# A change to a kernel

A Trainium2 kernel in raw Bass. Each change is traced through the code before it is run; then its result is given, and at the end why.

## The inputs

From the reference program:

~~~python
kernel_name = 'mk_lm_tower_d2_tok_ids256_r4_7c9a2e'
~~~

The reference program's inputs, by name, type and shape:

~~~text
x: int32 [64, 256]
L0_tok_emb_table: float32 [256, 64]
L0_tok_W1: float32 [64, 128]
L0_tok_b1: float32 [64]
L0_tok_W2: float32 [64, 64]
L0_tok_b2: float32 [64]
L0_tok_gamma: float32 [64]
L0_tok_beta: float32 [64]
L0_attn_x_mix: float32 [6, 64]
L0_attn_W_r: float32 [64, 64]
L0_attn_W_k: float32 [64, 64]
L0_attn_W_v: float32 [64, 64]
L0_attn_W_o: float32 [64, 64]
L0_attn_A_w: float32 [64, 64]
L0_attn_B_w: float32 [64, 64]
L0_attn_b_w: float32 [64]
L0_attn_A_a: float32 [64, 64]
L0_attn_B_a: float32 [64, 64]
L0_attn_b_a: float32 [64]
L0_attn_A_g: float32 [64, 128]
L0_attn_B_g: float32 [128, 64]
L0_attn_k_k: float32 [64]
L0_attn_k_a: float32 [64]
L0_attn_r_k: float32 [64]
L0_attn_gn_w: float32 [64]
L0_attn_gn_b: float32 [64]
L0_ffn_gamma: float32 [64]
L0_ffn_beta: float32 [64]
L0_ffn_Wr: float32 [64, 8]
L0_ffn_br: float32 [8]
L0_ffn_W1: float32 [8, 64, 128]
L0_ffn_b1: float32 [8, 128]
L0_ffn_W2: float32 [8, 128, 64]
L0_ffn_b2: float32 [8, 64]
L1_attn_qkv_w: float32 [64, 192]
L1_attn_qkv_b: float32 [192]
L1_attn_proj_w: float32 [64, 64]
L1_attn_proj_b: float32 [64]
L1_ffn_W_gat: float32 [64, 16]
L1_ffn_att_src: float32 [4, 4]
L1_ffn_att_dst: float32 [4, 4]
L1_ffn_b_gat: float32 [16]
L1_ffn_ln_gamma: float32 [16]
L1_ffn_ln_beta: float32 [16]
L1_ffn_W1: float32 [4, 64, 128]
L1_ffn_b1: float32 [4, 128]
L1_ffn_W2: float32 [4, 128, 64]
L1_ffn_b2: float32 [4, 64]
L1_ffn_edge_index: int32 [2, 262144]
~~~

## The kernel

This version passes the check below. Parts that the changes do not touch are left out, as marked.

~~~python
from contextlib import ExitStack
import numpy as np
import concourse.bass as bass
from concourse import mybir
ALU=mybir.AluOpType; ACT=mybir.ActivationFunctionType; AX=mybir.AxisListType
F32=mybir.dt.float32; I32=mybir.dt.int32; U32=mybir.dt.uint32; BF16=mybir.dt.bfloat16
P=128; D=64; M=16384; NT=M//P; EPS=1e-5
HALVES=[(0,slice(0,D)),(1,slice(D,P))]
GI=16
AI=32
T=256; C=64; NC=T//C; LANES=2; ITERS=64//2//LANES
DECAY=-0.6065306597126334
PE_STEPS="xg h0 proj glin vtok zz ss BKt At gtk bon G1 G2 L p2 x2 p4 x4 p8 x8 EE MKV E2 Z0 Z1 W W1T Sp0 O0 U1 Sp1 O1 U2 Sp2 O2 U3 O3 yT wo".split()
ACT_STEPS="h0s xs V th za sgt tw ta sq e1 e2 e3 lnk rn BKs Ats gts bons p2s p4s p8s EEs MKVs E2s Z0s W1Ts S1 S2 S3 Os osq lnv rstd yTs".split()
DVE_STEPS="oneh sg w cs cm a kq ssm kn A R b0 B t1 kp K rk g1 g2 l o d1 d2 d4 d8 Z1 W U1 U2 U3 mu oc var on gw gb bv ob og h".split()
# ... lines 16 to 19 left out
NE=262144; EC=NE//P
# ... lines 21 to 24 left out
ROW=24
# ... lines 26 to 29 left out
        self.ps=banks; self.pe=pe; self.act=act; self.dve=dve; self.first=first
# ... lines 31 to 33 left out
def network():
    steps=[("x",1<<b,1<<lv if lv<LOC else 0) for lv in range(1,LOC+1) for b in range(lv-1,-1,-1)]
    for j in range(1,XL+1):
        steps+=[("sign",j,0),("move",2*j-1,0)]+[("x",16<<b,0) for b in range(j-1,-1,-1)]
        steps+=[("move",2*j,0)]+[("x",1<<b,0) for b in range(LOC-1,-1,-1)]
    return steps
def prog(nc, x, embT_d, w1T_d, tb1_d, w2T_d, rows_d, proj_d, wv_d, ag_d, lora_d, bg_d, wo_d, cols_d,
         gam_d, wr_d, br_d, w1_d, b1_d, w2_d, b2_d, qkv_d, proj1_d, wg_d, att_d, lw1_d, lb1_d, lw2_d, lb2_d, fin_d, edges, out):
    with ExitStack() as ctx:
        sb=lambda n,s,d=F32: ctx.enter_context(nc.sbuf_tensor(n,s,d))
        pt=lambda n,s,d=F32: ctx.enter_context(nc.psum_tensor(n,s,d))
        sem=lambda n: ctx.enter_context(nc.semaphore(n))
# ... lines 46 to 52 stand in the diff
        def bump(off,end):
            at=[off]
            def take(shape,dt=F32):
                n=int(np.prod(shape)); n=n if dt!=BF16 else (n+1)//2
                v=arena[:,at[0]:at[0]+n]; at[0]+=n
                assert at[0]<=end,(at[0],end)
                if dt!=F32: v=v.bitcast(dt)
                if len(shape)==2: v=v.rearrange("p (a b) -> p a b",b=shape[1])
                if len(shape)==3: v=v.rearrange("p (a b c) -> p a b c",b=shape[1],c=shape[2])
                return v
            take.at=at
            return take
# ... lines 65 to 67 left out
        thr=sb("node_thresholds",[P,NT],I32); frow=sb("row_firsts_all",[P,P]); piv=sb("pivots",[P,RC//64]); prevk=sb("previous_row_last",[P,1])
        r1=sb("search_a",[P,NT]); r2=sb("search_b",[P,NT]); r3=sb("search_c",[P,NT]); idx1=sb("pivot_row_idx",[P,NT],I32); idx2=sb("key_block_idx",[P,NT],I32)
        endp=sb("end_pos",[P,NT]); startp=sb("start_pos",[P,NT]); none_=sb("no_edges",[P,NT]); sidx=sb("start_idx",[P,NT],I32); eidx=sb("end_idx",[P,NT],I32)
        zrow=sb("zero_word",[1,1]); rowk=sb("row_flags",[P,8]); rowi=sb("row_ints",[P,8],I32); fidx=sb("first_end_idx",[P,1],I32); didx=sb("first_dst_idx",[P,1],I32)
        sorting=bump(S0,TOTAL); K=[sorting([RC]),sorting([RC])]
        late=bump(A0,C0); gidx=late([RC],I32); cont=late([RC]); neg=late([RC]); nodeG=late([NT,ROW]); esf=late([NT,4])
        rowx=late([3,20]); crow=late([2,20]); fixr=late([ROW]); fixw=late([2,4]); dst0=late([ROW]); cT=late([5,P]); cM=late([P+1]); cS=late([P+1]); zfill=bump(11400,C0)([512])
        land2=bump(D0,TOTAL)([NT,32]); land3=bump(A0,C0)([NT,64]); same=bump(3*RC,C0)([RC])
        strm=bump(C0,D0); adx=strm([RC,4]); rch=strm([NB*CW,ROW]).rearrange("p (s c) f -> p s c f",s=NB)
        ee=strm([CW,4]); mm_=strm([CW+1,4]); xe=strm([2*CW,4]).rearrange("p (k c) f -> p k c f",k=2); carry=strm([2,ROW])
        s_ld=sem("edges_loaded"); s_const=sem("constants_ready"); s_v=sem("dve_step"); s_key=sem("keys_ready")
        s_sd=sem("sort_block_ready"); s_st=sem("sort_block_stored"); s_sl=sem("sort_block_loaded")
        s_ks=sem("keys_stored"); s_fr=sem("row_firsts_loaded"); s_i2=sem("search_indices_ready"); s_l2=sem("pivots_gathered"); s_l3=sem("blocks_gathered")
        s_eps=sem("end_positions_ready"); s_ep=sem("end_positions_stored"); s_epl=sem("start_positions_loaded"); s_zf=sem("zeros_for_terms_ready"); s_zs=sem("terms_zeroed")
        s_gi=sem("gather_indices_ready"); s_ads=sem("dst_terms_scattered"); s_adl=sem("dst_terms_loaded"); s_d0=sem("first_dst_gathered")
        s_gat=[sem(f"gathered_{k}") for k in range(NB)]; s_sum=sem("sums_ready"); s_sst=[sem(f"sums_stored_{k}") for k in range(NB)]
        s_xa=sem("exp_arguments_ready"); s_xd=sem("exp_done"); s_ct=sem("carry_ready"); s_cp=sem("carry_transposed"); s_ca=sem("carry_exp_arguments"); s_ce=sem("carry_exp_done")
        s_fg=sem("first_ends_gathered"); s_fw2=sem("first_ends_ready"); s_fs=sem("first_ends_scattered"); s_eg=[sem(f"ends_gathered_{g}") for g in range(NT//32)]
        s_na=sem("node_exp_arguments"); s_ne=sem("node_exp_done")
        front=bump(A0,S0)
# ... lines 88 to 93 left out
        tab=front([2,2*D]); tm=front([2,D]); tst=front([4])
        embT=front([256])[0:D]; w1T=front([D])[0:D]; w2T=front([D])[0:D]; tb1=front([1])[0:D]; hT=front([256])[0:D]
# ... lines 96 to 99 left out
        s_tv=sem("table_variance")
        early=bump(front.at[0],S0); dst_i=early([EC],I32); src_i=early([EC],I32)
        L=[]
        for l in range(LANES):
            B=Lane(PS[4*l:4*l+4],sem(f"pe_step_{l}"),sem(f"act_step_{l}"),sem(f"dve_step_{l}"),1); L.append(B)
            B.ld=sem(f"tokens_loaded_{l}"); B.tk=front([512],I32)
            B.oneh=front([2,512]); B.x=front([257]); B.h0=front([4,D]); B.th=front([T]); B.za=front([T])
            B.sg=front([2,T]); B.w=front([T]); B.a=front([T]); B.cs=front([T]); B.e1=front([T])
            B.e2=front([T]); B.e3=front([T]); B.kq=front([T]); B.kp=front([T])
# ... lines 109 to 115 left out
        s_w=sem("weights_loaded"); s_c=sem("masks_ready"); s_cb=sem("masks_copied"); s_prep=sem("weights_ready");
        s_t=sem("table_matmul"); s_ta=sem("table_act"); s_tt=sem("table_ready"); s_out=sem("out_stored"); s_z=sem("zeros_ready"); s_g=sem("pool_chain")
        col=lambda n: cols[:,COLS.index(n):COLS.index(n)+1]
        STEPS=dict(pe=PE_STEPS,act=ACT_STEPS,dve=DVE_STEPS)
        def mk(eng,me):
            def wait(l,i,*names):
                for e,st,sm in (("pe",PE_STEPS,L[l].pe),("act",ACT_STEPS,L[l].act),("dve",DVE_STEPS,L[l].dve)):
                    at=[st.index(nm.split(":")[1]) for nm in names if nm.split(":")[0]==e]
                    if at: eng.wait_ge(sm,i*len(st)+max(at)+(2 if e=="dve" else 1))
                if me=="pe": nc.tensor.ldweights(zero_b[:,:],tile_position=(0,0))
            return wait
        def c4(t): return t.rearrange("p (c t) -> p c t",c=4)
# ... lines 128 to 134 stand in the diff
        iot=sb("iota8",[P,8]); iot_i=sb("iota8_i",[P,8],I32); mk_i=sb("mask_iota",[P,2],I32); mkf=sb("mask_iota_f",[P,2])
        eps=sb("eps",[P,1])
        xn=bump(C0,D0)([NT,D])
        sq=bump(C0+8192,D0)([NT,D])
        lst=sb("ln_stat",[P,4,NT])
        s_la=sem("norm_to_act"); s_lb=sem("norm_from_act"); s_lc=sem("norm_log")
        def lanes(pref,n,banks,first=0):
            return [Lane(PS[l*banks:(l+1)*banks],sem(f"{pref}_pe_{l}"),sem(f"{pref}_act_{l}"),sem(f"{pref}_dve_{l}"),first) for l in range(n)]
        big=bump(A0,C0); xTa=big([NT//2,P])
        take=bump(C0+8192,D0)
        GC=NT//2; lgs=take([GC,8]); t8=take([GC,8]); q0=take([GC,8]); q1=take([GC,8]); lg2=take([GC,8])
        m1=take([GC]); m2=take([GC]); i1=take([GC]); dd0=take([GC]); w12=take([2,GC]); iom=take([8])
        wfa=take([NT+4,8]); gT=take([8,512])
# ... lines 148 to 158 stand in the diff
            B.PT=take([4,P]); B.mx=take([8]); B.rs=take([8]); B.o=take([D]); B.oT=take([P])
        GL=lanes("gat",2,4,first=1); take=bump(C0+8192,D0)
        for B in GL:
            B.xs=take([4,D]); B.xT=take([512]); B.tm=take([4,16])
        YL=lanes("ffn1",2,4,first=1); take=bump(D0,D0+5130)
        for B in YL:
            B.xT=take([512]); B.hT=take([2,512]); B.ys=take([2,512])
        s_xst=[sem("xT_stored_0"),sem("xT_stored_1")]; s_tst=[sem("table_stored_0"),sem("table_stored_1")]
        s_xld=[sem("xT_loaded_0"),sem("xT_loaded_1")]; s_yst=[[sem(f"y{q}_stored_{l}") for l in range(2)] for q in range(2)]
        s_fw=sem("layer0_weights_loaded"); s_w2=sem("layer1_weights_loaded"); s_one=sem("ones_rows_ready")
        def need(eng,B,steps,i,*names,gate=False):
            for e,sm in (("pe",B.pe),("act",B.act),("dve",B.dve)):
# ... lines 171 to 178 left out
        GT=32; NG=NT//GT
        fa_=bump(C0,C0+8192)
# ... lines 181 to 186 left out
        ends=bump(C0+8192+NB*CW*ROW+2048,D0)([NT,ROW])
        fy=bump(S0,TOTAL); yb=[fy([8,4*D]),fy([8,4*D])]
        s_th=sem("gate_difference_ready"); s_tw=sem("gate_tanh_ready"); s_yl=[sem("y_loaded_0"),sem("y_loaded_1")]; s_yu=sem("y_used"); s_fn=sem("tokens_ready"); s_fv=sem("final_variance"); s_fl=sem("final_log"); s_fr2=sem("final_rstd")
        s_fin=sem("final_rows_loaded"); s_ya=sem("y_added")
# ... lines 191 to 193 left out
        sums3=sums_d.rearrange("(p c) f -> p c f",p=P)
        x4=xTd.rearrange("(n p) t -> p n t",p=D); y4=yd.rearrange("(n p) (q f) -> p n q f",p=P,q=2)
        @block.sync
        def _(sp):
# ... lines 198 to 201 left out
            for q,(d,s) in enumerate([(embT[:,:],embT_d),(w1T[:,:],w1T_d),(w2T[:,:],w2T_d),(tb1[:,:],tb1_d),(rows[:,:,:],rows_d),
# ... lines 203 to 210 left out
                    sp.wait_ge(s_st,16*n)
                    sp.dma_start(K[1-k].rearrange("p (q l) -> p q l",l=16),sortx).then_inc(s_sl,16)
            sp.wait_ge(s_sd,2*XL+1)
            sp.dma_start(keys2,K[0]).then_inc(s_ks,16)
            sp.dma_start(piv_d,piv[:,:]).then_inc(s_ks,16)
            with nc.allow_non_contiguous_dma(reason="one word per row"):
                sp.dma_start(first_d.unsqueeze(1),piv[:,0:1]).then_inc(s_ks,16)
            sp.dma_start(ep_d[0:1].unsqueeze(0),zrow[:,:]).then_inc(s_ep,16)
            sp.wait_ge(s_ks,48)
            sp.dma_start(frow[:,:],first_d.unsqueeze(0).broadcast_to((P,P))).then_inc(s_fr,16)
            with nc.allow_non_contiguous_dma(reason="one word per row"):
                sp.dma_start(prevk[1:P,:],keys2[0:P-1,RC-1:RC]).then_inc(s_fr,16)
# ... lines 223 to 231 stand in the diff
            with nc.allow_non_contiguous_dma(reason="node order"):
                sp.dma_start(ep_d[1:M+1].rearrange("(t q) -> q t",q=P),endp[:,:]).then_inc(s_ep,16)
                sp.wait_ge(s_ep,32)
                sp.dma_start(startp[:,:],ep_d[0:M].rearrange("(t q) -> q t",q=P)).then_inc(s_epl,16)
            x4=xTd.rearrange("(n p) t -> p n t",p=D)
            t4=tbl.rearrange("(n p) f -> p n f",p=P)
            sp.wait_ge(s_zf,1)
            sp.dma_start(ad_e.rearrange("(p a b) f -> p a (b f)",p=P,a=16),zfill.unsqueeze(1).broadcast_to((P,16,512))).then_inc(s_zs,16)
            with sp.Fori(0,GI) as i:
                for l in range(2):
                    need(sp,GL[l],G_STEPS,i,"act:xTs")
                    sp.dma_start(x4[:,bass.ds(i*2+l,1),:],GL[l].xT[0:D].unsqueeze(1)).then_inc(s_xst[l],16)
# ... lines 244 to 247 left out
            def y_load(i):
                for l in range(2):
                    if i: need(sp,YL[l],Y_STEPS,i-1,"pe:h3")
                    sp.dma_start(YL[l].xT[0:D].unsqueeze(1),x4[:,i*2+l:i*2+l+1,:]).then_inc(s_xld[l],16)
# ... lines 252 to 257 left out
            sp.wait_ge(s_ads,16*NT)
            sp.dma_start(adx,ad_e.rearrange("(p c) f -> p c f",p=P)).then_inc(s_adl,16)
# ... lines 260 to 273 left out
            with sp.Fori(1,NT//16) as i:
                y_in(i,False)
            sp.wait_ge(s_fn,1)
            sp.dma_start(out.rearrange("(n p) f -> p n f",p=P), H[:,:,:]).then_inc(s_out,16)
            sp.wait_ge(s_out,16)
        @block.gpsimd
        def _(pool):
            G=nc.gpsimd; n=[0]
            def lk(ins):
                n[0]+=1; ins.then_inc(s_g,1); pool.wait_ge(s_g,n[0])
            lk(G.iota(rowp_i[:,:], pattern=[[0,1]], base=0, channel_multiplier=1))
            lk(G.iota(sgn_i[:,:], pattern=[[0,8]], base=0, channel_multiplier=1))
            lk(G.iota(thr[:,:], pattern=[[P,NT]], base=1, channel_multiplier=1))
            lk(G.memset(zrow[:,:],0.0)); lk(G.memset(prevk[:,:],0.0))
            G.memset(zero_b[:,:],0.0).then_inc(s_const,1)
            pool.wait_ge(s_const,1)
            lk(G.iota(iot_i[:,:],pattern=[[1,8]],base=0,channel_multiplier=0))
            lk(G.iota(mk_i[:,:],pattern=[[0,2]],base=0,channel_multiplier=1))
            G.memset(ones_f[:,:],1.0).then_inc(s_mc,1)
            pool.wait_ge(s_mc,1)
            lk(G.memset(raw[:,:,:],0.0))
            lk(G.memset(graw[:,:,:],0.0)); lk(G.memset(wo[:,:,:],0.0)); G.memset(lora[:,:,:],0.0).then_inc(s_z,1)
            pool.wait_ge(s_z,1)
            lk(G.iota(ip_i[:,:],pattern=[[P,2]],base=0,channel_multiplier=1))
            lk(G.memset(onesblk[:,:],0.0));
            lk(G.memset(flag[:,:],1.0))
            lk(G.memset(onesblk[0:D,0:D],1.0)); lk(G.memset(onesblk[D:P,D:P],1.0))
            lk(G.memset(flag.rearrange("p (c t) -> p c t",c=NC)[:,:,0:1],0.0))
            aff=lambda o,pat,mult,base,op: G.affine_select(out=o,in_=ones_f[0:o.shape[0],0:64] if len(o.shape)==2 and o.shape[1]==64 else ones_f[:,:],compare_op=op,fill=0.0,base=base,pattern=pat,channel_multiplier=mult)
# ... lines 303 to 306 left out
            lk(G.iota(jb_i[:,:],pattern=[[1,4],[0,16]],base=0,channel_multiplier=0))
            G.iota(pb_i[:,:],pattern=[[0,1]],base=0,channel_multiplier=1).then_inc(s_c,1)
# ... lines 309 to 311 left out
            G.memset(zfill,0.0).then_inc(s_zf,1)
            pool.wait_ge(s_i2,1)
            for t in range(NT):
                G.indirect_dma_start(out=land2[:,t,:],out_offset=None,in_=piv_d,in_offset=bass.IndirectOffsetOnAxis(ap=idx1[:,t:t+1],axis=0)).then_inc(s_l2,16)
            pool.wait_ge(s_i2,2)
            for t in range(NT):
                G.indirect_dma_start(out=land3[:,t,:],out_offset=None,in_=keysb,in_offset=bass.IndirectOffsetOnAxis(ap=idx2[:,t:t+1],axis=0)).then_inc(s_l3,16)
            pool.wait_ge(s_gi,1); pool.wait_ge(s_zs,16)
            for i in range(GI):
                for l in range(2):
                    need(pool,GL[l],G_STEPS,i,"dve:rd")
                    for t in range((i*2+l)*4,(i*2+l)*4+4):
                        G.indirect_dma_start(out=ad_e,out_offset=bass.IndirectOffsetOnAxis(ap=sidx[:,t:t+1],axis=0),
                            in_=nodeG[:,t,20:24],in_offset=None,bounds_check=NE-1,oob_is_err=False).then_inc(s_ads,16)
            ended(pool,GL,G_STEPS,GI)
            for l in range(2): pool.wait_ge(s_tst[l],16*GI)
            G.indirect_dma_start(out=dst0,out_offset=None,in_=tbl,in_offset=bass.IndirectOffsetOnAxis(ap=didx[:,0:1],axis=0)).then_inc(s_d0,16)
            for j in range(NCH):
                if j>=NB: pool.wait_ge(s_sst[j%NB],16*(j//NB))
                for c in range(CW):
                    G.indirect_dma_start(out=rch[:,j%NB,c,:],out_offset=None,in_=tbl,
                        in_offset=bass.IndirectOffsetOnAxis(ap=gidx[:,j*CW+c:j*CW+c+1],axis=0)).then_inc(s_gat[j%NB],16)
            for k in range(NB): pool.wait_ge(s_sst[k],16*len(range(k,NCH,NB)))
            G.indirect_dma_start(out=fixr,out_offset=None,in_=sums_d,in_offset=bass.IndirectOffsetOnAxis(ap=fidx[:,0:1],axis=0)).then_inc(s_fg,16)
            pool.wait_ge(s_fw2,1)
            G.indirect_dma_start(out=sums_d,out_offset=bass.IndirectOffsetOnAxis(ap=fidx[:,0:1],axis=0),in_=fixr,in_offset=None).then_inc(s_fs,16)
            pool.wait_ge(s_fs,16)
            for t in range(NT):
                G.indirect_dma_start(out=ends[:,t,:],out_offset=None,in_=sums_d,in_offset=bass.IndirectOffsetOnAxis(ap=eidx[:,t:t+1],axis=0)).then_inc(s_eg[t//GT],16)
        @block.tensor
        def _(pe):
            mm=lambda o,a,b,st=True,sp_=True: nc.tensor.matmul(o,a,b,start=st,stop=sp_,skip_group_check=True)
            ps0=L[0].ps
            pe.wait_ge(s_w,16*16)
            mm(ps0[0][0:D,0:256],w1T[:,:],embT[:,:]).then_inc(s_t,1)
            pe.wait_ge(s_ta,1)
            for v in range(2):
                r=mm(ps0[1][:,v*D:(v+1)*D],hT[:,v*P:(v+1)*P],w2T[:,:])
# ... lines 350 to 353 left out
            def it(i):
# ... lines 355 to 359 left out
                def xg(l,B,w):
                    w("dve:oneh")
                    for h,s in halves:
                        for v in range(2):
                            r=mm(B.ps[0][s,0:T],tab[:,v,0:D],B.oneh[:,v,h*T:(h+1)*T],v==0,v==1)
                    return r
                step(xg)
                def h0(l,B,w):
                    for t in range(4):
                        for v in range(2):
                            r=mm(B.ps[1][:,t*D:(t+1)*D],B.oneh[:,v,t*P:(t+1)*P],tab[:,v,D:2*D],v==0,v==1)
                    return r
                step(h0)
                def proj(l,B,w):
                    w("act:xs")
                    for q in range(4):
                        o=B.ps[q//2][:,(q%2)*T:(q%2+1)*T]
                        mm(o,wx[:,q,:],B.x[:,1:257],True,False); r=mm(o,ws[:,q,:],B.x[:,0:256],False,True)
                    return r
                step(proj)
                def glin(l,B,w):
                    for h,s in halves:
                        o=B.ps[2][:,h*T:(h+1)*T]
                        mm(o,gx[:,h,:],B.x[:,1:257],True,False); r=mm(o,gsf[:,h,:],B.x[:,0:256],False,True)
                    return r
                step(glin)
                def vtok(l,B,w):
                    for c in range(4):
                        for h,s in halves:
                            o=B.ps[3][s,c*D:(c+1)*D]
                            mm(o,B.x[s,1+c*D:1+c*D+D],vx[s,:],True,False); r=mm(o,B.x[s,c*D:c*D+D],vs[s,:],False,True)
                    return r
                step(vtok)
                def zz(l,B,w):
                    w("act:th","act:za")
                    mm(B.ps[1][:,0:T],lora[:,0,:],B.th[:,:]); return mm(B.ps[1][:,T:2*T],lora[:,1,:],B.za[:,:])
                step(zz)
                def ss(l,B,w):
                    w("act:sq","act:sgt")
                    return mm(B.ps[2][:,0:T],onesblk[:,:],B.sq[:,:])
                step(ss)
                def each(o,a,b,l,B):
                    for c in range(4):
                        for h,s in halves:
                            r=mm(o(c)[s],a(c)[s],b(c)[s])
# ... lines 405 to 414 left out
                def gtk(l,B,w):
                    w("dve:sg","dve:ssm")
                    for c in range(4):
                        for h,s in halves:
                            r=mm(B.ps[2][s,T+c*D:T+(c+1)*D],B.sg[:,h,c*D:(c+1)*D],bg[:,:])
                    return r
                step(gtk)
                def bon(l,B,w):
                    w("dve:rk","act:Ats")
                    for c in range(4):
                        for h,s in halves:
                            r=mm(B.ps[3][s,T+c:T+c+1],B.rk[s,c*D:(c+1)*D],col("r_k")[s])
# ... lines 427 to 496 left out
                for c in range(4):
                    if c:
                        def U(l,B,w):
                            w("act:W1Ts",f"act:S{c}")
                            for h,s in halves: r=mm(B.ps[2][s,c*D:(c+1)*D],B.W1T[s,c,:],B.S[s,c,:])
                            return r
                        step(U)
                    if c<3:
                        def Sp(l,B,w):
                            if c: w(f"dve:U{c}")
                            for h,s in halves:
                                o=B.ps[1][s,c*D:(c+1)*D]
                                mm(o,B.BK[s,0,c,:],uu(B,c)[s],True,False)
                                r=mm(o,B.BK[s,1,c,:],B.V[s,c,:],False,c==0)
                                if c: r=mm(o,idh[s],B.S[s,c,:],False,True)
                            return r
                        step(Sp)
                    def Oc(l,B,w):
                        if c==3: w("dve:U3")
                        for h,s in halves:
                            o=B.ps[3][s,c*D:(c+1)*D]
                            mm(o,B.g1[s,c,1,:],uu(B,c)[s],True,False)
                            r=mm(o,B.g2[s,c,1,:],B.V[s,c,:],False,c==0)
                            if c: r=mm(o,B.AR[s,c,1,:],B.S[s,c,:],False,True)
# ... lines 521 to 526 left out
                def wof(l,B,w):
                    w("act:yTs")
                    for t in range(2):
                        r=mm(B.ps[0][:,T+t*P:T+(t+1)*P],B.yT[:,t*P:(t+1)*P],wo[:,:,:].rearrange("p h d -> p (h d)"))
# ... lines 531 to 536 left out
            pe.wait_ge(s_mc,1); pe.wait_ge(s_fw,16*10)
            def turned(g):
# ... lines 539 to 541 left out
                r.then_inc(s_xt,1)
            def logits(g):
                pe.wait_ge(s_xs,g+1)
                for u in range(4):
                    for l,s in HALVES: r=mm(PS[(2,6)[g//8]+l][:,(4*(g%8)+u)*8:(4*(g%8)+u+1)*8],xTa[s,4*g+u,:],fwr[s,:])
                r.then_inc(s_lg,1)
            turned(0)
            for g in range(1,NK+1):
                if g<NK: turned(g)
                logits(g-1)
            for b in range(8):
                pe.wait_ge(s_gw,b//4+1)
                if b>=4: pe.wait_ge(s_ws,b-3)
                for k in range(4):
                    for u in range(4):
                        t=8*(2*b+k//2)+2*u+k%2
                        r=mm(PS[(4,5,0,1)[b%4]][32*k:32*k+32,u*P:(u+1)*P],wfa[:,t:t+4,:].rearrange("p a b -> p (a b)"),ident[:,:])
                r.then_inc(s_wt,1)
            pe.wait_ge(s_ws,8); pe.wait_ge(s_xs,NK)
            LAST=8*NK
            def hidden(l,n):
# ... lines 563 to 588 stand in the diff
                    for B in AL:
                        need(pe,B,A_STEPS,i,*names)
                        fn(B).then_inc(B.pe,1)
                def xT(B):
                    pe.wait_ge(B.dve,i*len(A_STEPS["dve"])+1)
                    return mm(B.ps[0][0:D,0:P],B.xs,ident[:,:])
                step(xT,"act:xs")
                def qkv(B):
                    for h,s in HALVES:
                        w=slice(h*D,(h+1)*D)
                        mm(B.ps[0][s,P:P+D],aw[0:D+1,0:D],B.xT[0:D+1,w])
                        mm(B.ps[0][s,P+D:2*P],aw[0:D+1,D:2*D],B.xT[0:D+1,w])
                        for _,s2 in HALVES: r=mm(B.ps[0][s2,2*P+h*D:2*P+(h+1)*D],B.xT[0:D+1,w],aw[0:D+1,2*D:3*D])
                    return r
                step(qkv,"act:xTs")
                step(lambda B: mm(B.ps[1][:,:],B.Q,B.K.rearrange("p h j -> p (h j)")),"act:q","dve:kb")
                def PT(B):
                    for g in range(4): r=mm(B.ps[1][:,g*P:(g+1)*P],B.E[:,2*g:2*g+2,:].rearrange("p a b -> p (a b)"),ident[:,:])
                    return r
                step(PT,"act:ex","dve:sb")
                def pv(B):
                    for h,s in HALVES:
                        for g in range(4):
                            r=mm(B.ps[0][s,384+g*16:384+(g+1)*16],B.PT[:,g,h*D:(h+1)*D],B.V[:,h,g*16:(g+1)*16])
                    return r
                step(pv,"act:PTs","dve:vb")
                step(lambda B: mm(B.ps[0][0:D,0:P],B.o,ident[:,:]),"dve:on")
                step(lambda B: mm(B.ps[0][:,448:512],B.oT[0:D+1],ap[0:D+1]),"act:oTs")
            ended(pe,AL,A_STEPS,AI)
            with pe.Fori(0,GI) as i:
# ... lines 619 to 622 left out
                def xT(B):
                    for t in range(4): r=mm(B.ps[0][0:D,t*P:(t+1)*P],B.xs[:,t,:],ident[:,:])
                    return r
                step(xT,"act:xs")
                def hg(B):
                    for t in range(4): r=mm(B.ps[1][:,t*16:(t+1)*16],B.xT[0:D,t*P:(t+1)*P],gw[0:D])
# ... lines 629 to 631 left out
            with pe.Fori(0,GI) as i:
                def h(e,B): return mm(B.ps[e%2][:,:],lw1[0:D,e,:],B.xT[0:D])
                def y(e,B):
                    for t in range(4): r=mm(four(B.ps[2+e//2][:,:])[:,t,(e%2)*D:(e%2+1)*D],B.hT[:,e%2,t*P:(t+1)*P],lw2[:,e,:])
                    return r
                for k,e in [("h",0),("h",1),("y",0),("h",2),("y",1),("h",3),("y",2),("y",3)]:
                    for l,B in enumerate(YL):
# ... lines 639 to 652 left out
        def _(act):
            A=nc.scalar
            act.wait_ge(s_t,1)
            A.activation(hT[:,:],L[0].ps[0][0:D,0:256],ACT.Relu,bias=tb1[:,0:1]).then_inc(s_ta,1)
# ... lines 657 to 664 left out
            for l in range(LANES): act.dma_start(L[l].tk[:,:],xr[l:l+1,:].broadcast_to((P,512))).then_inc(L[l].ld,16)
            def it(i):
# ... lines 667 to 671 left out
                for l in range(LANES):
                    wait(l,i,"dve:oneh")
                    act.dma_start(L[l].tk[:,:],xr[bass.ds((i+1)*LANES+l,1),:].broadcast_to((P,512))).then_inc(L[l].ld,16)
# ... lines 675 to 679 left out
                step(lambda B:A.activation(B.w[:,:],B.ps[1][:,0:T],ACT.Tanh,scale=0.5,bias=col("b_w2")),"pe:zz")
                step(lambda B:A.activation(B.a[:,:],B.ps[1][:,T:2*T],ACT.Tanh,scale=0.5,bias=col("b_a2")),"pe:zz")
                step(lambda B:A.activation(B.sq[:,:],B.ps[0][:,T:2*T],ACT.Square,scale=col("k_k")),"pe:proj")
                step(lambda B:A.activation(B.e1[:,:],B.cs[:,:],ACT.Exp),"dve:cs")
                step(lambda B:A.activation(B.e2[:,:],B.cm[:,:],ACT.Exp),"dve:cm")
                step(lambda B:A.activation(B.e3[:,:],B.cs[:,:],ACT.Exp,scale=-1.0),"dve:cs")
                step(lambda B:A.activation(B.rn[:,:],B.b0[:,:],ACT.Ln,scale=float(2**30)),"dve:ssm")
                step(lambda B:A.activation(B.rn[:,:],B.rn[:,:],ACT.Exp,scale=-0.5,bias=lnb[:,0:1]),"act:lnk")
# ... lines 688 to 703 left out
                step(lambda B:A.activation(B.st[:,:,2],B.st[:,:,1],ACT.Ln,scale=1.0/D,bias=lnb[:,1:2]),"dve:var")
# ... lines 705 to 711 left out
            def norm_act(k):
                for c in range(2):
# ... lines 714 to 717 left out
                    A.activation(lst[:,2,h],lst[:,1,h],ACT.Ln,scale=1.0/D,bias=eps[:,0:1]).then_inc(s_lc,1)
                    act.wait_ge(s_lc,nl[0]//2)
                    A.activation(lst[:,3,h],lst[:,2,h],ACT.Exp,scale=-0.5).then_inc(s_lb,1)
            norm_act(0); norm_act(1)
            act.wait_ge(s_fw,16*10)
            for g in range(NK):
                act.wait_ge(s_xt,g+1)
                A.activation(xTa[:,4*g:4*g+4,:].rearrange("p u t -> p (u t)"),PS[g%2][:,:],ACT.Identity,scale=fgam[:,0:1],bias=fgam[:,1:2]).then_inc(s_xs,1)
            for c in range(2):
                act.wait_ge(s_gd,c+1)
                A.activation(dd0,dd0,ACT.Tanh,scale=0.5).then_inc(s_gt,1)
                for b in range(4*c,4*c+4):
                    act.wait_ge(s_wt,b+1)
                    A.copy(gT[:,b,:],PS[(4,5,0,1)[b%4]][:,:]).then_inc(s_ws,1)
# ... lines 732 to 740 stand in the diff
                def step(fn,*names):
                    for l,B in enumerate(AL):
                        need(act,B,A_STEPS,i,*names)
                        fn(B,l).then_inc(B.act,1)
                def xs(B,l):
                    return A.copy(B.xs.unsqueeze(1),xn[:,bass.ds(i*4+l,1),:])
                step(xs)
                step(lambda B,l:A.copy(B.xT[0:D],B.ps[0][0:D,0:P]),"pe:xT")
                def q(B,l):
                    A.copy(B.Q[0:D,0:D],B.ps[0][0:D,P:P+D]); return A.copy(B.Q[D:P,D:P],B.ps[0][D:P,P:P+D])
                step(q,"pe:qkv")
                step(lambda B,l:A.activation(B.E,B.E,ACT.Exp,scale=8**-0.5),"dve:sb")
# ... lines 753 to 756 left out
            def gat(i,first):
                def step(fn,*names):
                    for l,B in enumerate(GL):
# ... lines 760 to 773 left out
            for j in range(NCH):
                for i in range(FPC*j,min(FPC*j+FPC,GI)):
                    for u in range(4):
                        for B in YL:
                            need(act,B,Y_STEPS,i,f"pe:h{u}")
                            A.activation(B.hT[:,u%2,:],B.ps[u%2][:,:],ACT.Gelu,bias=lb1[:,u:u+1]).then_inc(B.act,1)
# ... lines 780 to 785 left out
            for g in range(NG):
# ... lines 787 to 790 left out
                A.activation(F.st[:,2,:],F.st[:,1,:],ACT.Ln,scale=1.0/16,bias=eps[:,0:1]).then_inc(s_fl,1)
# ... lines 792 to 796 left out
        def _(dve):
# ... lines 798 to 830 left out
            for q,m in enumerate(["mr","mk","mw","ma"]):
# ... lines 832 to 840 left out
            bc=lambda r: rows[:,r,:].unsqueeze(1).broadcast_to((P,2,D))
            h0=tab[:,:,D:2*D]; xl=tab[:,:,0:D]
            lk(V.tensor_tensor(h0,L[0].ps[1][:,0:2*D].rearrange("p (v d) -> p v d",v=2),bc(0),ALU.add))
            def norm(dst,k):
                lk(V.tensor_reduce(tst[:,2:4],h0,AX.X,ALU.add))
                lk(V.tensor_scalar(tst[:,2:4],tst[:,2:4],1.0/D,None,ALU.mult))
                lk(V.tensor_tensor(dst,h0,tst[:,2:4].unsqueeze(2).broadcast_to((P,2,D)),ALU.subtract))
                lk(V.tensor_tensor(tm[:,:,:],dst,dst,ALU.mult))
                lk(V.tensor_reduce(tst[:,2:4],tm[:,:,:],AX.X,ALU.add))
                V.tensor_scalar(tst[:,2:4],tst[:,2:4],1.0/D,EPS,ALU.mult,ALU.add).then_inc(s_tv,1)
                dve.wait_ge(s_ta,3+2*k)
                lk(V.tensor_tensor(dst,dst,tst[:,0:2].unsqueeze(2).broadcast_to((P,2,D)),ALU.mult))
# ... lines 853 to 860 left out
            r4=lambda t,k: t.unsqueeze(1).broadcast_to((P,4)+tuple(t.shape[1:]))
            s4=lambda t: t.unsqueeze(2).broadcast_to((P,4,D))
            NET=network(); at=[0]; hold=[0.0]; src=[0]; PASS=8
            thf=thr[:,:].bitcast(F32)
            def exchange(d,up):
                x,y=K[src[0]],K[1-src[0]]
# ... lines 867 to 876 left out
            def below(t0,n,w,keys,c,out):
                lk(V.tensor_tensor(c,keys,thf[:,t0:t0+n].unsqueeze(2).broadcast_to((P,n,w)),ALU.is_lt))
                lk(V.tensor_reduce(out[:,t0:t0+n],c,AX.X,ALU.add))
            def sort_step():
                k=at[0]; at[0]+=1
                if k<len(NET):
                    kind,d,up=NET[k]
                    if kind=="x":
                        if NET[k-1][0]=="move": dve.wait_ge(s_sl,16*NET[k-1][1])
                        exchange(d,up); src[0]=1-src[0]
                    elif kind=="sign":
                        lk(V.tensor_scalar(K[1-src[0]],K[src[0]],sgm[:,d:d+1],None,ALU.mult)); src[0]=1-src[0]
                    else:
                        assert src[0]==merge_at((d+1)//2,(d+1)%2)
                        V.tensor_copy(rowbase[:,:],rowp_f[:,:]).then_inc(s_sd,1)
                        src[0]=1-src[0]
                elif k==len(NET):
                    assert src[0]==0
                    lk(V.tensor_copy(piv[:,:],K[0].rearrange("p (j k) -> p j k",k=64)[:,:,0]))
                    V.tensor_copy(rowbase[:,:],rowp_f[:,:]).then_inc(s_sd,1)
                elif k<=len(NET)+PASS:
                    t=(k-len(NET)-1)*NT//PASS; n=NT//PASS
                    dve.wait_ge(s_fr,32)
                    below(t,n,P,frow[:,:].unsqueeze(1).broadcast_to((P,n,P)),K[1].rearrange("p (t w) -> p t w",w=P),r1)
# ... lines 901 to 913 left out
            def it(i):
# ... lines 915 to 931 left out
                step(lambda B,l:V.scalar_tensor_tensor(out=B.AR[:,:,0,:],in0=c4(B.kq),scalar=-1.0,in1=c4(B.e2),op0=ALU.mult,op1=ALU.mult),"dve:kn","act:e2")
# ... lines 933 to 955 left out
                step(oc,"dve:mu")
# ... lines 957 to 965 left out
                step(lambda B,l:V.tensor_tensor(H[:,bass.ds((i*LANES+l)*4,4),:].rearrange("p (h t) d -> p h t d",t=2),B.ps[0][:,T:2*T].rearrange("p (t h d) -> p h t d",t=2,h=2),B.h0[:,:,:].rearrange("p (h t) d -> p h t d",t=2),ALU.add),"pe:wo","act:h0s")
# ... lines 967 to 975 left out
            def norm(src,dst,each=None):
                for c in range(2):
                    h=slice(c*D,(c+1)*D); row=lambda k: lst[:,k,h].unsqueeze(2).broadcast_to((P,D,D))
                    lk(V.tensor_reduce(lst[:,0,h],src[:,h,:],AX.X,ALU.add))
                    V.scalar_tensor_tensor(out=dst[:,h,:],in0=row(0),scalar=-1.0/D,in1=src[:,h,:],op0=ALU.mult,op1=ALU.add).then_inc(s_la,1)
# ... lines 981 to 983 left out
                    last=V.tensor_tensor(dst[:,h,:],dst[:,h,:],row(3),ALU.mult)
                    if each is None: lk(last)
                    else: last.then_inc(each,1); dve.wait_ge(each,c+1)
            norm(H[:,:,:],xn)
            b4=lambda t: t.unsqueeze(1).broadcast_to((P,4)+tuple(t.shape[1:]))
            norm(xn,xn,s_xn)
            V.tensor_scalar(iom,iot[:,:],-8.0,None,ALU.add)
            V.memset(wfa[:,NT:NT+4,:],0.0)
            V.tensor_copy(i2[0:D],ident[0:D,0:D]); V.tensor_copy(i2[D:P],ident[D:P,D:P])
            dve.wait_ge(s_fw,16*10)
            g8=lambda t: t.unsqueeze(2).broadcast_to((P,GC,8)); r8=lambda t: t.unsqueeze(1).broadcast_to((P,GC,8))
            for c in range(2):
                dve.wait_ge(s_lg,8*c+8)
                for l in range(2): last=V.tensor_tensor(lgs.rearrange("p (v l) e -> p v l e",l=2)[:,:,l,:],PS[(2,6)[c]+l][:,0:256].rearrange("p (t e) -> p t e",e=8),fbr.unsqueeze(1).broadcast_to((P,GC//2,8)),ALU.add)
                lk(last)
                for lv,m,q in ((lgs,m1,q0),(lg2,m2,q1)):
                    lk(V.tensor_reduce(m,lv,AX.X,ALU.max))
                    lk(V.tensor_tensor(t8,lv,g8(m),ALU.is_equal))
                    lk(V.tensor_tensor(t8,t8,r8(iom),ALU.mult))
                    lk(V.tensor_reduce(i1,t8,AX.X,ALU.min))
                    lk(V.tensor_tensor(q,r8(iom),g8(i1),ALU.is_equal))
                    if q is q0: lk(V.scalar_tensor_tensor(out=lg2,in0=q,scalar=-BIG,in1=lgs,op0=ALU.mult,op1=ALU.add))
                V.tensor_tensor(dd0,m1,m2,ALU.subtract).then_inc(s_gd,1)
                dve.wait_ge(s_gt,c+1)
                V.tensor_scalar(w12[:,0,:],dd0,0.5,0.5,ALU.mult,ALU.add)
                lk(V.tensor_scalar(w12[:,1,:],dd0,-0.5,0.5,ALU.mult,ALU.add))
                V.tensor_tensor(q0,q0,g8(w12[:,0,:]),ALU.mult)
# ... lines 1011 to 1041 stand in the diff
            lk(V.tensor_scalar(mk_i[:,0:1],mk_i[:,0:1],6,None,ALU.logical_shift_right))
            lk(V.tensor_copy(mkf[:,:],mk_i[:,:]))
            V.tensor_scalar(hmask,iot[:,:],mkf[:,1:2],None,ALU.is_equal)
            V.tensor_scalar(vmask,iot[:,0:2],mkf[:,0:1],None,ALU.is_equal)
            for B in AL:
                V.memset(B.xT[D:D+1],1.0); V.memset(B.oT[D:D+1],1.0)
                V.memset(B.Q[0:D,D:P],0.0); V.memset(B.Q[D:P,0:D],0.0).then_inc(B.dve,1)
            for B in AL: dve.wait_ge(B.dve,1)
            dve.wait_ge(s_w2,16*8)
            h8=lambda t: t.unsqueeze(2).broadcast_to((P,8,D))
            sc=lambda B: B.ps[1][:,:].rearrange("p (h j) -> p h j",h=8)
            def prepare(i):
                ki=K[0].bitcast(I32); kd=K[1].bitcast(I32)
                if i==13:
                    dve.wait_ge(s_l2,16*NT)
                    below(0,NT,32,land2,land2,r2)
# ... lines 1058 to 1061 left out
                if i==24:
                    dve.wait_ge(s_l3,16*NT)
                    below(0,NT,64,land3,land3,r3)
# ... lines 1065 to 1097 left out
            for i in range(AI):
                prepare(i)
                def step(fn,*names):
                    for l,B in enumerate(AL):
                        need(dve,B,A_STEPS,i,*names)
                        fn(B,l).then_inc(B.dve,1)
                step(lambda B,l:V.tensor_tensor(B.K,B.ps[0][:,P+D:2*P].unsqueeze(1).broadcast_to((P,8,D)),h8(hmask),ALU.mult),"act:q")
                def vb(B,l):
                    v=lambda t: t.rearrange("p (g e d) -> p g e d",g=8,e=2)
                    return V.tensor_tensor(v(B.V.rearrange("p w f -> p (w f)")),v(B.ps[0][:,2*P:3*P]),vmask.unsqueeze(1).unsqueeze(3).broadcast_to((P,8,2,8)),ALU.mult)
# ... lines 1108 to 1112 left out
                step(lambda B,l:V.tensor_tensor(B.o.rearrange("p (h d) -> p h d",h=8),B.ps[0][:,384:448].rearrange("p (h d) -> p h d",h=8),B.rs.unsqueeze(2).broadcast_to((P,8,8)),ALU.mult),"pe:pv","dve:rc")
                def hh(B,l):
                    v=H[:,bass.ds(i*4+l,1),:]
                    return V.tensor_tensor(v,v,B.ps[0][:,448:512].unsqueeze(1),ALU.add)
                step(hh,"pe:pj")
            ended(dve,AL,A_STEPS,AI)
            norm(H[:,:,:],xn)
            for B in GL: V.memset(B.tm,0.0).then_inc(B.dve,1)
            with dve.Fori(0,GI) as i:
                def step(fn,*names):
                    for l,B in enumerate(GL):
# ... lines 1124 to 1126 left out
                for k,(m,r_) in enumerate((("hgs","ms"),("hgs","md"))):
                    step(lambda B,l:V.tensor_tensor(B.tm,nodeG[:,bass.ds((i*2+l)*4,4),0:16],b4(gatt[:,k,:]),ALU.mult),"act:hgs",*(["dve:rs"] if k else []))
                    step(lambda B,l:V.tensor_reduce(nodeG[:,bass.ds((i*2+l)*4,4),16+4*k:20+4*k],B.tm.rearrange("p t (g e) -> p t g e",g=4),AX.X,ALU.add),f"dve:{r_}")
# ... lines 1130 to 1135 left out
            def bias1(i):
                for q in range(2):
                    for l,B in enumerate(YL):
# ... lines 1139 to 1143 left out
            for j in range(NCH):
# ... lines 1145 to 1160 left out
                lk(V.tensor_tensor(xe[:,0],mm_[:,0:CW,:],neg[:,cs].unsqueeze(2).broadcast_to((P,CW,4)),ALU.add))
# ... lines 1162 to 1166 left out
                lk(V.tensor_tensor(h4,h4,xe[:,1].unsqueeze(3).broadcast_to((P,CW,4,4)),ALU.mult))
# ... lines 1168 to 1174 left out
            V.tensor_copy(rowx[:,1,0:16].rearrange("p (g e) -> p g e",e=4),cr[:,20:24].unsqueeze(2).broadcast_to((P,4,4)))
            V.tensor_copy(rowx[:,1,16:20],cr[:,20:24])
            V.tensor_copy(rowx[:,2,:],rowk[:,6:7].broadcast_to((P,20))).then_inc(s_ct,1)
# ... lines 1178 to 1196 left out
            f4=lambda t: t.rearrange("p (g e) -> p g e",e=4); w4=lambda k: fixw[:,k,:].unsqueeze(2).broadcast_to((P,4,4))
# ... lines 1198 to 1203 left out
            for g in range(NG):
                F=FS[g%2]; ts=slice(g*GT,(g+1)*GT)
                E=ends[:,ts,:]; G4=nodeG[:,ts,:]
                g4=lambda t: t.rearrange("p n (g e) -> p n g e",g=4); x4_=lambda t: t.unsqueeze(3).broadcast_to((P,GT,4,4))
                r16=lambda k: fin[:,k,:].unsqueeze(1).broadcast_to((P,GT,16)); c16=lambda k: F.st[:,k,:].unsqueeze(2).broadcast_to((P,GT,16))
                e4=lambda t: t.unsqueeze(2).broadcast_to((P,GT,4))
# ... lines 1210 to 1244 left out
                for k in range(2): last=V.tensor_tensor(F.q4[:,k],iot[:,0:4].unsqueeze(1).broadcast_to((P,GT,4)),e4(F.mf2[:,:,k]),ALU.is_equal)
# ... lines 1246 to 1250 left out
                for u in range(GT//8):
                    k=g*(GT//8)+u; b=k%2
                    dve.wait_ge(s_yl[b],16*(k//2)+16)
                    V.tensor_tensor(ey(yt),ey(yb[b]),F.wf4[:,u*8:u*8+8,:].unsqueeze(3).broadcast_to((P,8,4,D)),ALU.mult).then_inc(s_yu,1)
# ... lines 1255 to 1257 left out
                    v=H[:,k*8:k*8+8,:]
# ... lines 1259 to 1261 left out
def kernel(**q):
# ... lines 1263 to 1269 left out
    rep=lambda v: _np.broadcast_to(v,(128,)+v.shape)
# ... lines 1271 to 1292 left out
~~~

## The check

Each version is built for the chip and then run in the instruction-level simulator with its race detector on. The run must end, and the outputs must be finite and agree with the reference within bounds. A version can fail by a data race, a semaphore race, a deadlock, NaN or inf, wrong values, a read of memory that it has not written, or a refusal by the build. The simulator fills memory that was never written with NaN and refuses most reads of bytes that still belong to an earlier tile.

## Change 1, to the kernel above

~~~diff
--- before.py
+++ after.py
@@ -46,7 +46,7 @@
         dram=lambda n,s,d=F32: nc.dram_tensor(n,s,d,kind="Internal").ap()
         xTd=dram("xT_d",(32*D,512)); tbl=dram("node_table",(M,ROW)); yd=dram("expert_out",(M,4*D))
         keys_d=dram("sorted_keys",(NE,)); sort_d=dram("sort_exchange",(NE,)); piv_d=dram("row_pivots",(P,RC//64)); first_d=dram("row_firsts",(P,))
-        ep_d=dram("end_positions",(M+1,)); ad_e=dram("edge_dst_terms",(NE,4)); sums_d=dram("sums_sorted",(NE,ROW))
+        ep_d=dram("end_positions",(M+1,)); gd=dram("expert_gates",(4,8,8,512)); ad_e=dram("edge_dst_terms",(NE,4)); sums_d=dram("sums_sorted",(NE,ROW))
         H=sb("h_res",[P,NT,D]); ident=sb("ident",[P,P]); ones_f=sb("ones_f",[P,P])
         A0=0; C0=12164; D0=31620; TOTAL=42300; S0=TOTAL-2*RC
         arena=sb("arena",[P,TOTAL])
@@ -128,7 +128,7 @@
         halves=HALVES
         s_mc=sem("layer_masks_ready")
         con=bump(D0+4400,S0)
-        fgam=con([2]); fwr=con([8]); fbr=con([8]); fw1=con([8,P]); fb1=con([8]); fw2=con([8,D]); fb2=con([D]); i2=con([D])
+        fgam=con([2]); fwr=con([8]); fbr=con([8]); fw1=con([8,P]); fb1=con([8]); fw2=con([8,D]); fb2=[con([4]),con([4])]; i2=con([D])
         con2=bump(D0+5130,S0)
         aw=con2([3*D]); ap=con2([D]); hmask=con2([8]); vmask=con2([2])
         gw=con2([16]); gatt=con2([2,16]); lw1=con2([4,P]); lb1=con2([4]); lw2=con2([4,D]); lb2=con2([4,D])
@@ -148,11 +148,12 @@
         FL=[]
         for l in range(2):
             B=Lane(PS[4*l:4*l+4],None,None,None,0); FL.append(B)
-            B.hT=big([2,512]); B.tm=take([2,512]); B.acc=take([512])
-            B.h,B.y=(sem(f"ffn0_{n}_{l}") for n in ("hidden","expert_out"))
-            B.ge,B.mu,B.ad=(sem(f"ffn0_{n}_{l}") for n in ("gelu","gated","added"))
+            B.hT=big([2,512]); B.acc=take([2,512]); B.tm=(take,big)[l]([2,512])
+            B.G=bump(C0+4096*l,C0+4096*l+4096)([2,4,512])
+            B.h,B.y,B.bk=(sem(f"ffn0_{n}_{l}") for n in ("hidden","expert_out","turned_back"))
+            B.ge,B.mu,B.ad,B.ha,B.gl=(sem(f"ffn0_{n}_{l}") for n in ("gelu","gated","added","result_added","gates_loaded"))
         s_xn=sem("ffn0_norm_half"); s_xt=sem("ffn0_turned"); s_xs=sem("ffn0_turned_copied"); s_lg=sem("ffn0_logits"); s_gd=sem("ffn0_gate_difference"); s_gt=sem("ffn0_gate_tanh")
-        s_gw=sem("ffn0_gates"); s_wt=sem("ffn0_gates_turned"); s_ws=sem("ffn0_gates_copied"); NK=NT//8
+        s_gw=sem("ffn0_gates"); s_wt=sem("ffn0_gates_turned"); s_ws=sem("ffn0_gates_copied"); s_gst=sem("ffn0_gates_stored"); NK=NT//8
         AL=lanes("attn1",4,2,first=1); take=bump(C0+8192,D0)
         for B in AL:
             B.xs=take([D]); B.xT=take([P]); B.Q=take([P]); B.K=take([8,D]); B.V=take([2,D]); B.E=take([8,D])
@@ -223,9 +224,22 @@
             for l in range(LANES):
                 sp.wait_ge(L[l].ld,16*(ITERS+1))
                 sp.wait_ge(L[l].dve,ITERS*len(DVE_STEPS)+1); sp.wait_ge(L[l].pe,ITERS*len(PE_STEPS)); sp.wait_ge(L[l].act,ITERS*len(ACT_STEPS))
-            for dst,src in [(fgam,gam_d),(fwr,wr_d),(fbr,br_d),(fw1,w1_d),(fb1,b1_d),(fw2,w2_d)]+[(fb2[32*k:32*k+8],b2_d) for k in range(4)]:
+            for dst,src in [(fgam,gam_d),(fwr,wr_d),(fbr,br_d),(fw1,w1_d),(fb1,b1_d),(fw2,w2_d)]:
                 sp.dma_start(dst,src).then_inc(s_fw,16)
-            for B in FL: sp.wait_ge(B.ad,5*NK); sp.wait_ge(B.y,9*NK)
+            with nc.allow_non_contiguous_dma(reason="one bias per partition"):
+                for l in range(2):
+                    for h,s in HALVES: sp.dma_start(fb2[l][s],b2_d.rearrange("(q a) d -> a d q",a=2)[h^l]).then_inc(s_fw,16)
+            for c in range(2):
+                sp.wait_ge(s_ws,4*c+4)
+                for j in range(4): sp.dma_start(gd[j,:,4*c:4*c+4,:],gT[32*j:32*j+8,4*c:4*c+4,:]).then_inc(s_gst,16)
+            sp.wait_ge(s_xt,NK)
+            for k in range(NK):
+                for l,B in enumerate(FL):
+                    if l==0 and k%8==0: sp.wait_ge(s_gst,64*(k//8+1))
+                    if k>=2: sp.wait_ge(B.mu,4*(k-1))
+                    for h,s in HALVES:
+                        sp.dma_start(B.G[s,k%2,:,:],gd[(k%2)*2+l].rearrange("(q a) b t -> a q b t",a=2)[h^l,:,k//2,:].unsqueeze(0).broadcast_to((D,4,512))).then_inc(B.gl,16)
+            for B in FL: sp.wait_ge(B.ha,NK); sp.wait_ge(B.y,8*NK); sp.wait_ge(B.bk,NK); sp.wait_ge(B.gl,32*NK)
             for dst,src in [(aw[0:D+1],qkv_d),(ap[0:D+1],proj1_d),(gw[0:D],wg_d),(gatt,att_d),(lw1[0:D],lw1_d),(lb1,lb1_d),(lw2,lw2_d),(lb2,lb2_d)]:
                 sp.dma_start(dst,src).then_inc(s_w2,16)
             sp.wait_ge(s_eps,1)
@@ -563,26 +577,29 @@
                 B=FL[l]; s=HALVES[l][1]
                 if n>=2: pe.wait_ge(B.ge,n-1)
                 mm(B.ps[n%2][:,:],fw1[s,n%8,:],xTa[s,4*(n//8):4*(n//8)+4,:].rearrange("p u t -> p (u t)")).then_inc(B.h,1)
-            def biased(l,k):
-                B=FL[l]; s=32*((k%2)*2+l); m=5*k
-                if m>=2: pe.wait_ge(B.mu,m-1)
-                for u in range(4): r=mm(B.ps[2+m%2][:,u*D:(u+1)*D],gT[s:s+8,k//2,u*P:(u+1)*P],fb2[s:s+8,:])
-                r.then_inc(B.y,1)
             def expert(l,n):
-                B=FL[l]; e=n%8; m=5*(n//8)+1+e//2; o=(e%2)*256
-                if e%2==0 and m>=2: pe.wait_ge(B.mu,m-1)
+                B=FL[l]; e=n%8; k=n//8; q=e//2; m=5*k+(0,1,3,4)[q]
+                if e%2==0:
+                    if q<2 and k: pe.wait_ge(B.mu,4*k-1+q)
+                    if q==2: pe.wait_ge(B.mu,4*k+2)
+                    if q==3: pe.wait_ge(B.ha,k) if k else pe.wait_ge(B.mu,1)
                 pe.wait_ge(B.ge,n+1)
-                for u in range(4): r=mm(B.ps[2+m%2][:,o+u*D:o+(u+1)*D],B.hT[:,n%2,u*P:(u+1)*P],fw2[:,e,:])
-                r.then_inc(B.y,1)
+                mm(B.ps[2+m%2][HALVES[(e%2)^l][1],:],fw2[:,e,:],B.hT[:,n%2,:]).then_inc(B.y,1)
+            def back(l,k):
+                B=FL[l]; m=5*(k+1)+2
+                pe.wait_ge(B.ad,3*k+3); pe.wait_ge(B.mu,4*k+5 if k+1<NK else 4*NK)
+                for u in range(4): r=mm(B.ps[2+m%2][:,u*D:(u+1)*D],B.acc[:,k%2,u*P:(u+1)*P],i2)
+                r.then_inc(B.bk,1)
             for n in range(2):
                 for l in range(2): hidden(l,n)
             for n in range(LAST):
-                if n%8==0:
-                    for l in range(2): biased(l,n//8)
+                if n%8==4 and n>8:
+                    for l in range(2): back(l,n//8-1)
                 for l in range(2): expert(l,n)
                 for l in range(2):
                     if n+2<LAST: hidden(l,n+2)
-            for B in FL: pe.wait_ge(B.mu,5*NK); pe.wait_ge(B.ge,LAST)
+            for l in range(2): back(l,NK-1)
+            for B in FL: pe.wait_ge(B.ha,NK); pe.wait_ge(B.ge,LAST)
             pe.wait_ge(s_w2,16*8)
             with pe.Fori(0,AI) as i:
                 def step(fn,*names):
@@ -732,9 +749,9 @@
             for n in range(8*NK):
                 for B in FL:
                     act.wait_ge(B.h,n+1)
-                    if n>=2: act.wait_ge(B.y,9*((n-2)//8)+(n-2)%8+2)
+                    if n>=2: act.wait_ge(B.y,n-1)
                     A.activation(B.hT[:,n%2,:],B.ps[n%2][:,:],ACT.Gelu,bias=fb1[:,n%8:n%8+1]).then_inc(B.ge,1)
-            for B in FL: act.wait_ge(B.ad,5*NK)
+            for B in FL: act.wait_ge(B.ha,NK)
             norm_act(2)
             s_=slice
             with act.Fori(0,AI) as i:
@@ -1011,31 +1028,30 @@
                 lk(V.tensor_tensor(q1,q1,g8(w12[:,1,:]),ALU.mult))
                 V.tensor_tensor(wfa[:,c*GC:(c+1)*GC,:],q0,q1,ALU.add).then_inc(s_gw,1)
                 dve.wait_ge(s_gw,c+1)
-            e2=lambda t: t.rearrange("p (e u d) -> p e u d",e=2,u=4)
+            def result(l,k):
+                B=FL[l]; m=5*(k+1)+2; v=H[:,8*k:8*k+8,:].rearrange("p (u a) d -> p u a d",a=2)[:,:,l,:]
+                dve.wait_ge(B.bk,k+1)
+                V.tensor_tensor(v,v,B.ps[2+m%2][:,0:256].rearrange("p (u d) -> p u d",u=4),ALU.add).then_inc(B.ha,1)
             for k in range(NK):
-                hv=[H[:,8*k:8*k+8,:].rearrange("p (u a) d -> p u a d",a=2)[:,:,l,:] for l in range(2)]
-                for l,B in enumerate(FL):
-                    dve.wait_ge(B.y,9*k+1)
-                    V.tensor_tensor(hv[l],hv[l],B.ps[2+(5*k)%2][:,0:256].rearrange("p (u d) -> p u d",u=4),ALU.add).then_inc(B.mu,1)
                 for q in range(4):
-                    m=5*k+1+q
+                    m=5*k+(0,1,3,4)[q]
+                    if q==2 and k:
+                        for l in range(2): result(l,k-1)
                     for l,B in enumerate(FL):
-                        w=wfa[:,8*k:8*k+8,2*q:2*q+2].rearrange("p (u a) e -> p a e u",a=2)[:,l].unsqueeze(3).broadcast_to((P,2,4,D))
-                        dve.wait_ge(B.y,9*k+2*q+3)
-                        if q==0 and k: dve.wait_ge(B.ad,5*k)
-                        V.tensor_tensor(e2(B.tm[:,q%2,:] if q else B.acc),e2(B.ps[2+m%2][:,:]),w,ALU.mult).then_inc(B.mu,1)
+                        dve.wait_ge(B.y,8*k+2*q+2)
+                        if q==0:
+                            dve.wait_ge(B.gl,32*k+32)
+                            if k>=2: dve.wait_ge(B.bk,k-1)
+                        if q==1 and k: dve.wait_ge(B.ad,3*k)
+                        if q==3: dve.wait_ge(B.ad,3*k+1)
+                        V.scalar_tensor_tensor(out=B.tm[:,q%2,:] if q else B.acc[:,k%2,:],in0=B.ps[2+m%2][:,:],scalar=fb2[l][:,q:q+1],in1=B.G[:,k%2,q,:],op0=ALU.add,op1=ALU.mult).then_inc(B.mu,1)
                     if q:
                         for l,B in enumerate(FL):
-                            dve.wait_ge(B.mu,m+1)
-                            if q>1: dve.wait_ge(B.ad,5*k+q-1)
-                            V.tensor_tensor(B.acc,B.acc,B.tm[:,q%2,:],ALU.add).then_inc(B.ad,1)
-                for l,B in enumerate(FL):
-                    dve.wait_ge(B.ad,5*k+3)
-                    V.tensor_tensor(B.acc[:,0:256],B.acc[:,0:256],B.acc[:,256:512],ALU.add).then_inc(B.ad,1)
-                for l,B in enumerate(FL):
-                    dve.wait_ge(B.ad,5*k+4)
-                    V.tensor_tensor(hv[l],hv[l],B.acc[:,0:256].rearrange("p (u d) -> p u d",u=4),ALU.add).then_inc(B.ad,1)
-            for B in FL: dve.wait_ge(B.ad,5*NK); dve.wait_ge(B.y,9*NK); dve.wait_ge(B.ge,8*NK)
+                            dve.wait_ge(B.mu,4*k+q+1)
+                            if q>1: dve.wait_ge(B.ad,3*k+q-1)
+                            V.tensor_tensor(B.acc[:,k%2,:],B.acc[:,k%2,:],B.tm[:,q%2,:],ALU.add).then_inc(B.ad,1)
+            for l in range(2): result(l,NK-1)
+            for B in FL: dve.wait_ge(B.ha,NK); dve.wait_ge(B.y,8*NK); dve.wait_ge(B.ge,8*NK)
             norm(H[:,:,:],xn)
             V.memset(eps[:,:],EPS)
             lk(V.tensor_scalar(mk_i[:,1:2],mk_i[:,0:1],63,3,ALU.bitwise_and,ALU.logical_shift_right))
~~~

### Trace

1. Hunks in order.
- `gd` is a new DRAM tensor (4,8,8,512).
- `fb2` becomes two [P,4] tiles, so `i2` moves down.
- `FL` changes: `acc` is [2,512], and lane 1's `tm` comes from `big`. `G` [2,4,512] per lane lies on C0..C0+8192. New semaphores are `bk`, `ha`, `gl` and `s_gst`.
- SP loads the biases transposed, stores `gT` to `gd`, reloads it broadcast into `G`, and has new end waits.
- PE drops `biased`. `expert` now gives a transposed product per half bank, and `back` is added.
- ACT waits `B.y` at n-1, and `ha` at the end.
- DVE uses a fused bias-and-gate instruction per q, adds into `acc`, and runs `result`.

2. Space. `take` starts at C0+8192=20356. Its earlier tiles take 5·512+256+128+8+1056+4096=8104 words, reaching 28460. Lane 0 adds 2048 and lane 1 adds 1024, giving 31532. The limit D0 is 31620, so 88 words (352 bytes) remain. `big` holds 8192+2·1024 for `hT` plus 1024 for lane 1's `tm`, ending at 11264. That is below both C0=12164 and `zfill` at 11400. `con` shrinks. It fits.

3. Does the index mapping of gates agree? The transposes put `gT[32*k+e,b,u*P+p]` as the gate of tile 8(2b+k//2)+2u+k%2. SP reads `gd[(k%2)*2+l]` at block `k//2`, which is group k, lane l. For half h, `[h^l]` with "(q a)" selects expert 2q+(h^l). `expert` writes half `(e%2)^l`, so e%2=h^l. The bias uses the same `[h^l]`. `xTa[s,4k+u]` holds tile 8k+2u+l, matching `v` in `result`. Values agree.

4. Are the operands legal? `scalar_tensor_tensor` takes one PSUM tensor, one SBUF tensor and a [P,1] pointer scalar, all starting at partition 0. The Trainium skill's PSUM page allows VectorE one PSUM tensor input. The output is fp32 in SBUF. Expert matmuls give 64 partitions × 512 fp32, which is one bank, and the two experts use different quadrants, so their start flags do not clear each other's bits. `back` uses lhsT [128,128] and `i2` [128,64], with four disjoint column pieces and no accumulation. `i2` is written by DVE long before the first `ad` that `back` waits on, in the same strict FIFO.

5. Bank turns. Slots run q0,q1,back(k-1),q2,q3 with m=5k+0,1,2,3,4, alternating banks 2 and 3.
- k=0: q2 (m=3) follows q1 and waits `mu`≥2; q3 (m=4) follows q0 and waits `mu`≥1.
- k=1: q0 (m=5, bank 3) follows q2 and waits `mu`≥3; q1 waits 4; back(0) (m=7) waits `mu`≥5; q2 waits 6; q3 waits `ha`≥1.
- k=15: back(15), m=82 on bank 2, waits `mu`≥64.
Every reader is covered. DVE reads after `y`≥8k+2q+2, which is both experts of the pair.

6. Can it deadlock? At k=1, DVE does q0 and q1, then `result(l,0)` waits `bk`≥1. PE issues back(0) at n=12, needing `ad`≥3 and `mu`≥5, both given before. PE's q3 then needs `ha`≥1, which `result` gives before DVE waits for q3. ACT's `y`≥n-1 is the count after expert n-2, which freed `hT[n%2]`. No cycle is found.

7. Buffer reuse on DVE. `acc[k%2]` at q0 waits `bk`≥k-1, meaning back(k-2) has read it. `tm[1]` at q1 waits `ad`≥3k, and at q3 waits 3k+1. `tm[0]` at q2 is covered by the wait at q1. Does `G` overwrite live `xn`? SP waits `s_xt`≥NK, after every `turned` matmul has read it. The later `norm(H[:,:,:],xn)` follows DVE's wait of `gl`≥512.

8. The late loads of `con2` wait `ha`, `y`, `bk` and `gl` at their totals, which covers the readers of `fw1`, `fw2`, `fb2` and `i2`. The `s_fw` total stays 6+4=10 DMAs, matching `16*10`.

9. Does each DMA wait name particular DMAs? Take `s_gst`. The loop over c issues four stores after `s_ws`≥4, then four more after `s_ws`≥8, with no `s_gst` wait between. Only afterwards, at k=0, l=0, does SP wait `s_gst`≥64. All eight stores may be in flight, with 128 increments due. The Trainium skill's DMA page says completion is not FIFO per issuing engine, and that when DMAs in flight share a semaphore a partial threshold can be filled by the later ones. So 64 can be reached partly by c=1 stores while a c=0 store is still writing `gd[j,:,0:4,:]`. The first load then reads `gd[...,0,:]`. Nothing printed closes this; the wait of 128 comes only at k=8.

10. The same question for `gl`. Each k gives 32 increments per lane (two halves). The only throttle is `if k>=2: sp.wait_ge(B.mu,4*(k-1))`, so k=0 and k=1 are issued back to back: four DMAs in flight, 64 increments due. DVE at k=0 waits `dve.wait_ge(B.gl,32*k+32)`=32, which the k=1 loads may help fill. In a middle trip, at k=2 SP waits only `mu`≥4 (k=0 consumed), which does not show the k=1 loads landed, so DVE's wait of 64 can be met by loads of k=2. Only k=15 waits the full total. Both `G` slots share one semaphore per lane, whereas the existing `s_yl[b]` and `s_gat[j%NB]` have one per slot.

11. Correction check on step 9: could the time between `s_ws`≥4 and ≥8 order the two groups? The ACT copies of b=4..7 follow other engines' work, not any `s_gst` wait, so there is delay but no ordering.

12. Weighing. Arithmetic, space, banks and the PE/DVE/ACT handshake hold up. The faults are partial-threshold waits on shared DMA semaphores: first `s_gst`≥64 with 128 pending, then `gl`≥32 with 64 pending. Both are visible to a race detector on any schedule, since the structure permits different increments to meet the wait. A data race on `gd` or `G` would be the consequence, but the ambiguous wait is met first. The forecast is a semaphore race; the remaining chance is that the detector takes DMAs of one queue as completing in order.

Verdict before the run: it fails with a semaphore race (chance of passing: 22 in 100).

### Result

The version failed with a semaphore race.

~~~text
SemaphoreRace: SP (I-166) waits for semaphore $191 ffn0_gates_stored >= 64, which can be met by SP (I-155) (incremented it to 16), SP (I-156) (incremented it to 32), SP (I-157) (incremented it to 48), SP (I-158) (incremented it to 64) and also by SP (I-160) (incremented it to 80), SP (I-161) (incremented it to 96), SP (I-162) (incremented it to 112), SP (I-163) (incremented it to 128): on hardware the wait may pass after either.
~~~

## Trying a fix

Step 9 found it: on semaphore 191 the c=0 stores I-155 to I-158 count to 64, and the c=1 stores I-160 to I-163 can fill I-166's wait instead. Step 10's `gl` slip is mended too. Waits between batches cure both without adding semaphores.

~~~diff
--- before.py
+++ after.py
@@ -232,4 +232,5 @@
             for c in range(2):
                 sp.wait_ge(s_ws,4*c+4)
+                if c: sp.wait_ge(s_gst,64)
                 for j in range(4): sp.dma_start(gd[j,:,4*c:4*c+4,:],gT[32*j:32*j+8,4*c:4*c+4,:]).then_inc(s_gst,16)
             sp.wait_ge(s_xt,NK)
@@ -237,4 +238,5 @@
                 for l,B in enumerate(FL):
                     if l==0 and k%8==0: sp.wait_ge(s_gst,64*(k//8+1))
+                    if k: sp.wait_ge(B.gl,32*k)
                     if k>=2: sp.wait_ge(B.mu,4*(k-1))
                     for h,s in HALVES:
~~~

The c=1 stores now follow the 64 increments of c=0, and each lane's loads for trip k follow all 32*k earlier increments, so no later increment can stand in for a counted one. SP waits only for DMAs already issued, so no cycle arises. Counts and space stay as they were. A second fault behind the first message remains possible, perhaps in reused arena space whose earlier users are left out, but the printed handshakes hold on a recount. Chance of passing: 82 in 100.

The patched version passed the check.

The run confirms that ordering both sets of DMAs passes the check; the patched version was not run on a chip, and the `gl` wait was not tested alone. It cures the fault. It gives up overlap: the c=1 stores wait for c=0 to land, and a lane's loads of trip k wait for those of k-1. Mending at the semaphores, one per store group and `G` slot, would keep that overlap.

## Why change 1 failed

A wait for a count is sound when every increment it did not count comes after the wait, or after the increments it counted. The Trainium skill's DMA page gives the reason: completion is not FIFO per issuing engine, and a later DMA's engine completions can fill an earlier DMA's count. It reports stale reads from such sharing on trn2, so harm is possible there. Before the change PE read `gT` in SBUF, with no trip through `gd`.

The trace in hindsight. Steps 9 and 11 decided it and hold: the time between the two `s_ws` waits delays the second group of stores but does not order it. Step 10's `gl` fault stands in the failing code by the same rule, but the message names only `ffn0_gates_stored`, so no run reported it. The patched version has neither: SP waits for the first group of stores before it issues the second, and for a lane's earlier loads before it issues the next. Step 12's doubt, that the detector might take one queue's DMAs as completing in order, is settled by the message.

To carry over. When a change adds DMA groups that increment one semaphore and a wait for only part of the total, check whether a later group can be issued before that wait has passed and also before the earlier group has landed. Queue order does not separate the groups, and a wait on another engine's semaphore does not by itself; it does so if the increments it counts come, directly or through other engines, after a wait for the first group to land. A wait for the earlier group before the later one is issued separates them, at the cost of overlap. A semaphore per group also does, as does one per buffer slot when the slot's next load is held until its last load has been waited for.
